# A change to a kernel

A Trainium2 kernel in raw Bass for eight cores. Each change is traced through the code before it is run; then its result is given, and at the end why.

## The inputs

The reference program's inputs, by name, type and shape, before any split over the cores:

~~~text
L0_attn_a_x: float32 [8, 512, 128]
L0_attn_a_qkv_w: float32 [384, 128]
L0_attn_a_qkv_b: float32 [384]
L0_attn_a_proj_w: float32 [128, 128]
L0_attn_a_proj_b: float32 [128]
L0_attn_b_Wq: float32 [16, 128, 64]
L0_attn_b_Wk: float32 [16, 128, 64]
L0_attn_b_Wv: float32 [16, 128, 64]
L0_attn_b_Wo: float32 [16, 64, 128]
L0_attn_b_bq: float32 [16, 64]
L0_attn_b_bk: float32 [16, 64]
L0_attn_b_bv: float32 [16, 64]
L0_attn_b_bo: float32 [128]
L0_ffn_ln_gamma: float32 [128]
L0_ffn_ln_beta: float32 [128]
L0_ffn_fc1_q: int32 [128, 512]
L0_ffn_fc1_scales: float32 [1, 512]
L0_ffn_fc1_bias: float32 [512]
L0_ffn_fc2_q: int32 [512, 128]
L0_ffn_fc2_scales: float32 [4, 128]
L0_ffn_fc2_bias: float32 [128]
~~~

## The kernel

This version passes the check below. Parts that the changes do not touch are left out, as marked.

~~~python
from contextlib import ExitStack
import numpy as np
import concourse.bass as bass
from concourse import mybir
F32 = mybir.dt.float32
F32R = mybir.dt.float32r
BF16 = mybir.dt.bfloat16
I32 = mybir.dt.int32
ALU = mybir.AluOpType
ACT = mybir.ActivationFunctionType
AX = mybir.AxisListType
CORES = 8
P = 128
D = 128
B, N = 8, 512
TT = N // P
EPS = 1e-5
HA, DA = 16, 8
HL = HA // CORES
NG = 4
GP = 4
# ... lines 22 to 29 stand in the diff
FT = FF // P
FU = 2
NU = N // FU
TU = TT // FU
SCALE_A = float(DA) ** -0.5
# ... lines 35 to 41 stand in the diff
def columns(widths, name):
    names = list(widths)
    start = sum(widths[n] for n in names[:names.index(name)])
    return slice(start, start + widths[name])
def wait(eng, sem, v):
    if v > 0:
        eng.wait_ge(sem, v)
# ... lines 49 to 71 left out
        sem = lambda n: ctx.enter_context(nc.semaphore(f"f_{n}"))
# ... lines 73 to 102 left out
def program(nc, d, out):
    with ExitStack() as ctx:
        sb = lambda n, s, t: ctx.enter_context(nc.sbuf_tensor(n, s, t))
        sem = lambda n: ctx.enter_context(nc.semaphore(n))
        BANKS = ctx.enter_context(nc.psum_tensor("bank", [P, 8, N], F32))
        bank = [BANKS[:, k, :] for k in range(8)]
        C1 = sb("first_consts", [P, sum(FIRST.values())], F32)
        C2 = sb("later_consts", [P, sum(LATER.values())], F32)
        CW = sb("wide_consts", [P, sum(WIDE.values())], F32)
        first = lambda n: C1[:, columns(FIRST, n)]
        later = lambda n: C2[:, columns(LATER, n)]
        wide = lambda n: CW[:, columns(WIDE, n)]
# ... lines 115 to 117 left out
        WO = sb("b_wo", [P, NP, P], F32)
# ... lines 119 to 129 left out
        WL = sb("b_wqk_lo", [P, NP, 2, P], F32R)
        BVW = sb("b_bv_wide", [P, NP, P], F32)
        BOV = sb("b_bo_total", [P, P], F32)
# ... lines 133 to 136 left out
        X = sb("x_own", [P, TT, P], F32)
# ... lines 138 to 150 left out
        NMW = [sb(f"a_neg_max{r}", [P, TT, P], F32) for r in R]
        PR = [sb(f"a_probs{kt}", [P, GP, N], F32) for kt in range(TT)]
# ... lines 153 to 160 left out
        Q2 = [sb(f"b_q2_{r}", [P, 2, N], F32R) for r in R]
        K2 = [sb(f"b_k2_{r}", [P, 2, N], F32R) for r in R]
# ... lines 163 to 170 left out
        XN = [XN0[:], PR[3][:, 0:2, :].rearrange("p b (t d) -> p b t d", t=TT)]
        XT = [XT0[:], PR[3][:, 2:4, :]]
        ROT = [ROT0[:], PR[2][:, 0, :]]
        LESS = [LESS0[:], PR[2][:, 1, :]]
# ... lines 175 to 185 stand in the diff
        P0, P1, P2, DS = PR[0][:, 0:2, :], PR[0][:, 2:4, 0:N - P], PR[1][:, 0:2, :], PR[1][:, 2:4, 0:N - P]
# ... lines 187 to 197 stand in the diff
        first_in = sem("first_in")
        tables_in = sem("tables_in")
# ... lines 200 to 203 left out
        arrived = [sem(f"xa_in{k}") for k in range(NG + 1)]
# ... lines 205 to 214 left out
        bias_total = sem("bias_total")
# ... lines 216 to 230 left out
        xt_copied = sem("a_xt_copied")
        qk_done = sem("a_qk_done")
        v_done = sem("a_v_done")
        rot_done = sem("a_rot_done")
        v_ready = sem("a_v_ready")
        vt_copied = sem("a_vt_copied")
        v_turned = sem("a_v_turned")
        hi_done = sem("a_hi_done")
        lo_done = sem("a_lo_done")
        sel_copied = sem("a_sel_copied")
# ... lines 241 to 249 stand in the diff
        max_added = sem("a_max_added")
        s_filled = sem("a_s_filled")
        exp_done = sem("a_exp_done")
# ... lines 253 to 256 left out
        o_done = sem("a_o_done")
        oc_turned = sem("a_oc_turned")
        oc_copied = sem("a_oc_copied")
# ... lines 260 to 276 left out
        rd_copied = [sem(f"b_rd_copied{r}") for r in R]
# ... lines 278 to 282 left out
        pairs = [(bank[7], bank[6]), (bank[0], bank[1])]
        RD_STEP = 16 * 2 * TT
# ... lines 285 to 307 stand in the diff
            return (bS if i == 0 else bM)[:, qk, :]
        def spread_bank(i):
            return bM[:, 0, :] if i == NP - 2 else bT
        @block.sync
        def _(sp):
            def load_batches(b, n):
# ... lines 314 to 328 stand in the diff
                wait(sp, z_done, i - 1)
                for h in R:
# ... lines 331 to 336 left out
            sp.dma_start(C1[:, 0:split], d["first"][:, 0:split]).then_inc(first_in, 16)
            load_batches(1, 1)
            sp.dma_start(C1[:, split:], d["first"][:, split:]).then_inc(tables_in, 16)
            load_batches(2, 2)
            load_batches(4, 2)
            sp.dma_start(CW[:], d["wide"].partition_broadcast(P)).then_inc(wide_in, 16)
            load_batches(6, 2)
            sp.dma_start(X[:], d["x_own"].rearrange("(t p) d -> p t d", p=P)).then_inc(x_in, 16)
            sp.dma_start(C2[:], d["later"]).then_inc(later_in, 16)
            sp.dma_start(Q1W[:], d["fc1_q"]).then_inc(ffn_w_in, 16)
            sp.dma_start(Q2W[:], d["fc2_q"].rearrange("(f p) n -> p f n", p=P)).then_inc(ffn_w_in, 16)
# ... lines 348 to 355 stand in the diff
                    sp.dma_start(TRI[h * DB:(h + 1) * DB, half], TRIANGLE[half * DB:(half + 1) * DB]).then_inc(halves_in, 16)
            for i in range(NP - 2):
                spread_recip(i)
            for c in range(FU):
                sp.wait_ge(F.x_new, F.count(1, c))
                sp.dma_start(out.rearrange("(t p) d -> p t d", p=P)[:, tiles_of(c), :], X[:, tiles_of(c), :])\
                    .then_inc(stored, 16)
            sp.wait_ge(stored, 16 * FU)
        @block.gpsimd
        def _(pool):
            def root(b):
                if b < B - LATE_BATCHES:
                    pool.wait_ge(a_var_done, b + 1)
                else:
                    late = b - (B - LATE_BATCHES)
                    pool.wait_ge(a_square_by_act, TT * (late + 1))
                    nc.gpsimd.tensor_scalar(a_ve[:, b], a_ve[:, b], 1.0 / D, EPS, ALU.mult, ALU.add).then_inc(a_var_by_pool, 1)
                    pool.wait_ge(a_var_by_pool, late + 1)
                nc.gpsimd.tensor_tensor(a_rstd[:, b], a_ve[:, b], MINUS_HALF[:, 0:TT], ALU.pow).then_inc(a_rstd_done, 1)
            def norm(u, batches=range(BPG)):
# ... lines 376 to 380 left out
                pool.wait_ge(a_rstd_done, BPG * (u + 1))
                for bl in batches:
                    b = u * BPG + bl
                    if u > 1:
                        pool.wait_ge(xt_turned, BEFORE[u] * BPG + bl + 1)
                    for t in range(TT):
# ... lines 387 to 396 stand in the diff
                for _ in w.shape[2:]:
                    zero = zero.unsqueeze(2)
                zero = zero.broadcast_to(list(w.shape))
                nc.gpsimd.tensor_tensor(hi, w, zero, ALU.add).then_inc(w_step, 1)
# ... lines 401 to 403 left out
            def ffn_weights():
                pool.wait_ge(ffn_w_in, 32)
                pool.wait_ge(wide_in, 16)
                nc.gpsimd.tensor_scalar(W1[:], Q1W[:], -128.0, None, ALU.add).then_inc(w_step, 1)
                nc.gpsimd.tensor_scalar(W2[:], Q2W[:], -128.0, None, ALU.add).then_inc(w_step, 1)
                nc.gpsimd.tensor_scalar(B2H[:], wide("b2"), 0.5, None, ALU.mult).then_inc(ffn_ready, 1)
                split.steps += 2
                pool.wait_ge(w_step, split.steps)
                nc.gpsimd.tensor_tensor(W1[:], W1[:], wide("fc1_s"), ALU.mult).then_inc(w_step, 1)
# ... lines 413 to 415 left out
                pool.wait_ge(w_step, split.steps)
# ... lines 417 to 420 left out
            def query_weights_hi(j):
                zero = ZERO[:].unsqueeze(2).unsqueeze(3).broadcast_to([P, 2, 2, P])
                nc.gpsimd.tensor_tensor(WH[:, j:j + 2], WQK[:, j:j + 2], zero, ALU.add).then_inc(w_step, 1)
# ... lines 424 to 430 stand in the diff
                pool.wait_ge(later_in, 16)
                for j in range(NP):
                    last = nc.gpsimd.tensor_copy(BVW[:, j, :], later("bv")[:, j:j + 1].broadcast_to([P, P]))
# ... lines 434 to 473 left out
            def bias_out(layer, c):
                pool.wait_ge(F.xn3_ready, F.count(layer, c))
                pool.wait_ge(bias_total, 1)
                nc.gpsimd.tensor_tensor(X[:, tiles_of(c), :], X[:, tiles_of(c), :],
                                        BOV[:].unsqueeze(1).broadcast_to([P, TU, P]), ALU.add).then_inc(F.x_biased, 1)
# ... lines 479 to 485 left out
            def den_first(i):
                pool.wait_ge(probs_masked, 2 * i + 1)
                wait(pool, den_done, i)
                nc.gpsimd.tensor_tensor(DS, P0[:, :, P:N], P1, ALU.add).then_inc(den_step, 1)
            def den_rest(i):
                pool.wait_ge(probs_masked, 2 * i + 2)
                for k in range(2):
                    pool.wait_ge(den_step, 3 * i + k + 1)
                    cols = slice(P + k * P, N - P)
                    nc.gpsimd.tensor_tensor(DS[:, :, cols], DS[:, :, cols], P2[:, :, k * 3 * P:k * 2 * P + 2 * P],
                                            ALU.add).then_inc(den_step, 1)
            nc.gpsimd.memset(MINUS_HALF[:], -0.5).then_inc(pool_set, 1)
# ... lines 498 to 504 stand in the diff
            for g in range(NG):
                nc.gpsimd.memset(VS[g][:, :, :, DA:DA + 1], 1.0).then_inc(v_set, 1)
            pool.wait_ge(pool_set, 2)
# ... lines 508 to 514 stand in the diff
            root(2 * BPG)
            root(2 * BPG + 1)
            norm(2)
# ... lines 518 to 524 stand in the diff
            for j in range(0, NP, 2):
# ... lines 526 to 550 left out
        def _(pe):
            def turn_x(u, bl):
                if (b := u * BPG + bl) < POOL_FROM:
# ... lines 554 to 568 stand in the diff
                        last = nc.tensor.matmul(pQK[u][k:k + 32, :], first("wqk")[:, rot * 32:(rot + 1) * 32],
                                                XT[SET[u]][:, bl, :], start=True, stop=True)
                last.then_inc(qk_done, 1)
            def project_v(u):
# ... lines 573 to 584 stand in the diff
                last.then_inc(v_turned, 1)
            def select(u, qk):
# ... lines 587 to 610 stand in the diff
                    nc.tensor.matmul(to[:, 0:2 * P], SEL[:, 0:P], SEL[:], start=True, stop=True)
# ... lines 612 to 646 stand in the diff
                                            start=(kt == 0), stop=(kt == TT - 1), skip_group_check=True)
                last.then_inc(pv_done, 1)
# ... lines 649 to 656 stand in the diff
                    last = nc.tensor.matmul(pX[m:m + 32, k * 36:(k + 1) * 36], tokens, first("sel_out"),
                                            start=True, stop=True)
# ... lines 659 to 664 stand in the diff
                    for m in range(TT):
                        rows = slice(m * ROWS, (m + 1) * ROWS)
                        last = nc.tensor.matmul(pX[rows, at:at + ROWS], ON[rows, p, :], IDENT[rows, rows],
                                                start=True, stop=True)
                last.then_inc(oc_turned, 1)
            def project_out(c):
                a, _ = F.banks[c]
# ... lines 672 to 678 stand in the diff
                    t = c + k * FU
# ... lines 680 to 682 left out
            def turn_h(layer, c):
                _, b = F.banks[c]
                pe.wait_ge(F.h_ready, F.count(layer, c))
                if layer == 0:
                    pe.wait_ge(max_reduced, UNITS)
# ... lines 688 to 713 left out
            def turn_xt(layer, c):
                _, b = F.banks[c]
# ... lines 716 to 719 left out
            def values(layer, c, k):
# ... lines 721 to 724 left out
                for half in range(2):
                    to = v_banks[c][k][half][:]
                    w = slice(half * N, (half + 1) * N)
                    if k > 0:
                        pe.wait_ge(F.v_copied, F.count(layer, c, 2 * TU, 2 * k + half - 1))
                    nc.tensor.matmul(to, XTH[:, xt], WVH[:, w], start=True, stop=False)
                    nc.tensor.matmul(to, XTH[:, xt], WVL[:, w], start=False, stop=False)
                    if half == 0:
                        pe.wait_ge(F.xt_lo, F.count(layer, c))
                    nc.tensor.matmul(to, XTL[:, xt], WVH[:, w], start=False, stop=True).then_inc(F.v_mm, 1)
            def sum_bias(j):
# ... lines 736 to 742 stand in the diff
                if i == 1:
                    pe.wait_ge(F.xt_lo, F.count(0, 1))
                elif i > 1:
# ... lines 746 to 825 left out
            def denominators(i):
                wait(pe, recip_done, i)
# ... lines 828 to 849 left out
            warm_up(2)
# ... lines 851 to 867 stand in the diff
                if (u := unit_at(k, "turn_x0")) is not None:
                    turn_x(u, 0)
                if (u := unit_at(k, "turn_x1")) is not None:
# ... lines 871 to 873 left out
                for qk in range(2):
                    if (u := unit_at(k, ("select_q", "select_k")[qk])) is not None:
                        select(u, qk)
                if (u := unit_at(k, "project_v")) is not None:
# ... lines 878 to 914 stand in the diff
                fc1_lo(0, 1, part)
            turn_xt(0, 0)
            fc2(0, 1)
            values(0, 0, 0)
# ... lines 919 to 977 left out
        def _(act):
            def copy_xt(u, bl):
                act.wait_ge(xt_turned, u * BPG + bl + 1)
                wait(act, qk_done, BEFORE[u] + 1)
                wait(act, v_done, BEFORE[u] + 1)
                nc.scalar.activation(XT[SET[u]][:, bl, :], pT[u][bl][:], ACT.Copy).then_inc(xt_copied, 1)
            def mean_late(n):
                b, t = B - LATE_BATCHES + n // TT, n % TT
                act.wait_ge(xa_in[b], 16)
                wait(act, a_mean_by_act, n - 3)
                nc.scalar.activation(OT[:, n % 4 * P:(n % 4 + 1) * P], XA[:, b, t, :], ACT.Copy, scale=-1.0 / D,
                                     accum_out=a_neg_mean[:, b, t:t + 1]).then_inc(a_mean_by_act, 1)
            def square_late(n):
                b, t = B - LATE_BATCHES + n // TT, n % TT
                act.wait_ge(a_mean_by_act, n + 1)
                wait(act, a_square_by_act, n - 3)
                nc.scalar.activation(OCT[:, n % 4 * P:(n % 4 + 1) * P], XA[:, b, t, :], ACT.Square, bias=a_neg_mean[:, b, t:t + 1],
                                     accum_out=a_ve[:, b, t:t + 1]).then_inc(a_square_by_act, 1)
            def copy_vt(u):
                act.wait_ge(v_done, u + 1)
                wait(act, v_turned, u)
                nc.scalar.activation(VT[:], pV[u][0:BPG * 32, :], ACT.Identity, bias=first("bv")[0:BPG * 32])\
                    .then_inc(vt_copied, 1)
            def high(u):
                act.wait_ge(rot_done, u + 1)
                wait(act, sel_done, 2 * (BEFORE[u] + 1))
                nc.scalar.activation(PARTS[SET[u]][0], ROT[SET[u]], ACT.Copy).then_inc(hi_done, 1)
            def less(u, qk):
                act.wait_ge(sel_done, 2 * u + qk + 1)
                wait(act, stacked, 2 * u if qk == 0 else 2 * u + 1)
# ... lines 1008 to 1023 stand in the diff
                nc.scalar.activation(OT[:], pO[:], ACT.Copy).then_inc(ot_copied, 1)
            def copy_rows(g):
                act.wait_ge(oc_turned, g + 1)
                w = BPG * ROWS
                dst = OCT[:].rearrange("p (h n) -> p h n", h=HL)[:, :, g * w:(g + 1) * w]
                nc.scalar.activation(dst, pX[:, 0:HL * w].rearrange("p (h n) -> p h n", h=HL), ACT.Copy)\
                    .then_inc(oc_copied, 1)
            def copy_ht(layer, c):
                _, b = F.banks[c]
# ... lines 1033 to 1036 left out
                nc.scalar.activation(F.HTH[c][:], b[:, 0:NU], ACT.Identity, scale=g, bias=s).then_inc(F.ht_copied, 1)
                nc.scalar.activation(F.HT[c][:], b[:, 0:NU], ACT.Identity, scale=g, bias=s).then_inc(F.ht_copied, 1)
# ... lines 1039 to 1046 left out
            def turn_hi(layer, c):
                _, b = F.banks[c]
# ... lines 1049 to 1056 left out
            def high_b(i, qk):
                dst, bias = ((QH, "bq"), (KH, "bk"))[qk]
# ... lines 1059 to 1062 left out
            def max_rows(i):
                act.wait_ge(nm_turned, i + 1)
                wait(act, st_filled, 3 * (i - 1))
                nc.scalar.activation(MX[i % 2], bT, ACT.Copy).then_inc(max_in, 1)
            def exp_b(i, part):
                act.wait_ge(st_filled, 3 * i + part + 1)
                if part == 0:
                    wait(act, b_pv, 4 * i)
                    wait(act, den_done, i)
                to, src = ((P0, bS), (P1, bL[:, :, 0:N - P]), (P2, bS))[part]
                nc.scalar.activation(to, src, ACT.Exp, scale=SCALE_B).then_inc(b_exp, 1)
            def copy_z(i):
                act.wait_ge(b_pv, TT * (i + 1))
                wait(act, wo_done, i - 1)
                nc.scalar.activation(Z[i % 2], bZ[:], ACT.Copy).then_inc(z_copied, 1)
# ... lines 1078 to 1083 left out
            start = columns(FIRST, "sel_q").start
            nc.scalar.activation(SEL[:], C1[:, start:start + 2 * P], ACT.Copy).then_inc(sel_copied, 1)
            high(0)
# ... lines 1087 to 1097 stand in the diff
                    exp_unit(k)
                if 0 <= (n := k - LAST_STATISTICS) < LATE_BATCHES * TT:
# ... lines 1100 to 1106 left out
                if (u := unit_at(k, "rotate")) is not None:
                    high(u)
                if (u := unit_at(k, "project_v")) is not None:
                    copy_vt(u)
# ... lines 1111 to 1125 stand in the diff
            for t in range(FT):
                silu(0, 1, t)
            turn_hi(0, 0)
            load_table(ACT.Exp)
# ... lines 1130 to 1132 left out
            act.wait_ge(s_filled, UNITS)
# ... lines 1134 to 1159 left out
        def _(dve):
# ... lines 1161 to 1174 left out
            def norm_a(b, tiles=range(TT)):
                u, bl = divmod(b, BPG)
# ... lines 1177 to 1182 left out
            def rotate(u):
                dve.wait_ge(qk_done, u + 1)
                wait(dve, hi_done, BEFORE[u] + 1)
                nc.vector.scalar_tensor_tensor(ROT[SET[u]], pQK[u][:], first("bqk"), first("rot"), ALU.add, ALU.mult)\
                    .then_inc(rot_done, 1)
# ... lines 1188 to 1192 left out
            def values_a(u):
                dve.wait_ge(v_turned, u + 1)
                dve.wait_ge(v_set, 2 * NG)
                src = pV[u][:, 0:TT * BPG * 32].rearrange("p (t b c) -> p t b c", t=TT, b=BPG)[:, :, :, 0:HL * DA]
                for bl in range(BPG):
                    last = nc.vector.tensor_copy(VS[u][:, :, bl * HL:(bl + 1) * HL, 0:DA],
                                                 src[:, :, bl].rearrange("p t (h d) -> p t h d", h=HL))
                last.then_inc(v_ready, 1)
            def stack(u, qk):
# ... lines 1202 to 1213 stand in the diff
                nc.vector.tensor_tensor(QS[g][:], pX[:], QS[g][:].bitcast(F32), ALU.add).then_inc(max_added, 1)
            def finish(g):
                dve.wait_ge(o_turned, 2 * g + 2)
                o = pX[:, 0:4 * 36].rearrange("p (k c) -> p k c", k=4)
                nc.vector.reciprocal(RDA[:], o[:, :, 32:36]).then_inc(o_recip, 1)
                dve.wait_ge(o_recip, g + 1)
                wait(dve, oc_turned, g)
                nc.vector.tensor_tensor(ON[:].rearrange("r h (k d) -> r k h d", d=DA),
                                        o[:, :, 0:32].rearrange("p k (h d) -> p k h d", h=GP),
                                        RDA[:].unsqueeze(3).broadcast_to([P, 4, GP, DA]), ALU.mult).then_inc(o_done, 1)
            def x_middle(c):
                a, _ = F.banks[c]
                dve.wait_ge(F.projected, F.count(0, c))
                dve.wait_ge(x_biased, 1)
                nc.vector.tensor_tensor(X[:, tiles_of(c), :], a[:, 0:NU].rearrange("p (t n) -> p t n", t=TU),
                                        X[:, tiles_of(c), :], ALU.add).then_inc(F.x_mid, 1)
# ... lines 1230 to 1266 left out
            def x_final(layer, c):
                dve.wait_ge(F.fc2_done, F.count(layer, c))
                dve.wait_ge(F.xr_ready, F.count(layer, c))
                nc.vector.scalar_tensor_tensor(X[:, tiles_of(c), :], F.out_banks[c][:, 0:NU].rearrange("p (t n) -> p t n", t=TU),
                                               0.5, F.XR[c][:], ALU.mult, ALU.add).then_inc(F.x_new, 1)
# ... lines 1272 to 1274 left out
            def turn_lo(layer, c):
                _, b = F.banks[c]
                dve.wait_ge(F.xt_hi, F.count(layer, c))
                cut = lambda tensor: tensor[:].rearrange("p (t n) -> p t n", t=TT)[:, tiles_of(c), :]
                nc.vector.tensor_tensor(cut(XTL), b[:, 0:NU].rearrange("p (t n) -> p t n", t=TU),
                                        cut(XTH).bitcast(F32), ALU.subtract).then_inc(F.xt_lo, 1)
# ... lines 1281 to 1289 stand in the diff
                    nc.vector.memset(ONE[h * DB:h * DB + 1].bitcast(F32), 1.0).then_inc(ones_set, 1)
            def low_b(i, qk):
                dst, hi, bias = ((QL, QH, "bq"), (KL, KH, "bk"))[qk]
                dve.wait_ge(b_hi, 2 * i + qk + 1)
                nc.vector.scalar_tensor_tensor(dst[i % 3], projected_b(i, qk), later(bias)[:, i:i + 1],
                                               hi[i % 3].bitcast(F32), ALU.add, ALU.subtract).then_inc(b_lo, 1)
            def reduce_b(i, part):
                dve.wait_ge(sm_filled, 3 * i + part + 1)
                if part == 0:
                    wait(dve, nm_turned, i - 1)
# ... lines 1300 to 1308 left out
            def recip_den(i):
                r = i % 2
                dve.wait_ge(den_done, i + 1)
                wait(dve, rd_copied[r], RD_STEP * (i // 2))
# ... lines 1313 to 1360 left out
            for k in range(-AHEAD, LAST_STEP):
# ... lines 1362 to 1365 left out
                if (u := unit_at(k, "values")) is not None:
                    values_a(u)
                if (u := unit_at(k - 1, "rotate")) is not None:
                    low(u)
# ... lines 1370 to 1389 stand in the diff
            unit_statistics(1, F.stats, F.stats_done)
            statistics(0, 1)
# ... lines 1392 to 1442 left out
def shape_constants():
    half = DA // 2
# ... lines 1445 to 1450 left out
    assert sin.shape[0] == 2 * half
    rot = np.concatenate([np.tile(cos, (2 * HL * BPG, 1)), np.tile(sin, (2 * HL * BPG, 1))], 0).astype(np.float32)
    sel = np.zeros((2, P, P), np.float32)
# ... lines 1454 to 1459 stand in the diff
        for dim in range(DA):
            for qk in range(2):
                for turned in range(2):
                    row = turned * 64 + bl * 32 + qk * HL * DA + hl * DA + dim
                    for term in range(3):
                        sel[qk, row, 32 * p + 1 + term * DA + dim] = 1.0
            mask[0, 32 * p + 1 + DA + dim] = -1.0
# ... lines 1467 to 1473 stand in the diff
    shared = {
        "x_all": c(i["L0_attn_a_x"]),
# ... lines 1476 to 1495 left out
    for core in range(CORES):
# ... lines 1497 to 1499 left out
        wqk = np.stack([w_own, w_own[:, :, turned]]).reshape(2 * 2 * HL * DA, D).T
        bqk = np.stack([np.broadcast_to(x.reshape(-1), (BPG, 2 * HL * DA)) for x in (b_own, b_own[:, :, turned])])
        wv = np.concatenate([w[2, own].reshape(HL * DA, D).T, np.zeros((D, 32 - HL * DA), np.float32)], 1)
        bv = np.zeros((P // 32, 32), np.float32)
        bv[:, 0:HL * DA] = b[2, own].reshape(-1)
        parts = tables | {"wqk": wqk, "wv": wv, "bqk": bqk.reshape(P, 1), "bv": bv.reshape(P, 1)}
        rows = {"bp": i["L0_attn_a_proj_b"], "b2": i["L0_ffn_fc2_bias"],
# ... lines 1507 to 1526 left out
~~~

## The check

Each version is built for the chip and then run in the instruction-level simulator with its race detector on. The run must end, and the outputs must be finite and agree with the reference within bounds. A version can fail by a data race, a semaphore race, a deadlock, NaN or inf, wrong values, a read of memory that it has not written, or a refusal by the build. The simulator fills memory that was never written with NaN and refuses most reads of bytes that still belong to an earlier tile.

## Change 1, to the kernel above

~~~diff
--- before.py
+++ after.py
@@ -22,8 +22,10 @@
 BPG = GP // HL
 ROWS = N // (P // DA)
 TOK = P // DA
-UNITS = NG * GP * TT
-AHEAD = 20
+HALF = GP // 2
+PER = HALF * TT
+UNITS = NG * PER
+AHEAD = 10
 HB, DB = 16, 64
 NP = HB // 2
 FF = 512
@@ -35,7 +37,7 @@
 SCALE_B = float(DB) ** -0.5
 MASKED = -1e30
 R = range(2)
-FIRST = {"wqk": 64, "wv": 32, "bqk": 1, "bv": 1, "mask_q": 1, "mask_k": 1, "ones_k": 1, "sel_out": 36,
+FIRST = {"wqk": 64, "wv": 32, "bqk": 1, "bv": 1, "mask_q": 1, "mask_k": 1, "ones_k": 1, "half": HALF, "sel_out": 36,
          "ident": P, "sel_q": P, "sel_k": P, "rot": N}
 LATER = {"wp": P, "gb": 2, "b1": FT, "bq": NP, "bk": NP, "bv": NP}
 WIDE = {"bp": P, "b2": P, "bo": P, "fc1_s": FF, "fc2_s": FT * P}
@@ -175,11 +177,8 @@
         PARTS = [(PARTS0[:, 0, :], PARTS0[:, 1, :]), (XTH[:], XTL[:])]
         QS = [Q1[g // 2][:, g % 2, :] for g in range(NG)]
         KS = [K1[g // 2][:, g % 2, :] for g in range(NG)]
-        KP = [[Q2[p // 2][:, p % 2, :] for p in range(GP)],
-              [K2[p // 2][:, p % 2, :] for p in range(GP)],
-              [WL[:, 2 * p:2 * p + 2].rearrange("p j q n -> p (j q n)") for p in range(GP)]]
-        KP.append(KP[0])
         slot = [t[r][:, k, :] for t in (Q1, K1, Q2, K2) for r in R for k in range(2)]
+        KP = [slot[8 + 2 * n:10 + 2 * n] for n in (2, 3, 1, 0)]
         QH, QL, KH, KL = (slot[3 * k:3 * k + 3] for k in range(4))
         MX = slot[12:14]
         ONE = slot[14][:, 0:P]
@@ -187,11 +186,13 @@
         Z = [PR[2][:, r, :] for r in R]
         RD = [PR[2][:, 2 + r, :] for r in R]
         VB = XA[:].rearrange("p b t d -> p (b t d)").rearrange("p (t e) -> p t e", t=TT)
-        pM, pS, pO, pX = [bank[0], bank[1], bank[6]], bank[2:4], bank[4], bank[5]
-        pT = [bank[2:4], bank[2:4], [bank[7], bank[7]], [bank[7], bank[7]]]
-        pQK = [bank[4], bank[2], bank[7], bank[7]]
-        pV = [bank[4], bank[4], bank[7], bank[7]]
-        pSel = [(bank[7], bank[5]), (bank[3], bank[2]), (bank[7], bank[7]), (bank[7], bank[7])]
+        pO, pX = bank[4], bank[5]
+        max_slots = [BANKS[:, 0:2, :], BANKS[:, 6:8, :]]
+        score_slots = [BANKS[:, 2:4, :], BANKS[:, 0:2, :]]
+        pT = [bank[2:4], bank[2:4], bank[2:4], [pX, pX]]
+        pQK = [bank[4], bank[2], bank[4], pX]
+        pV = [bank[4], bank[4], pX, pX]
+        pSel = [(bank[7], bank[5]), (bank[3], bank[2]), (pX, pX), (pX, pX)]
         SET = [0, 1, 0, 0]
         BEFORE = [-1, -1, 0, 2]
         bM, bS, bL, bO, bZ, bT, bD = BANKS[:, 0:2, :], BANKS[:, 2:4, :], BANKS[:, 6:8, :], bank[4], bank[5], bank[6], bank[7]
@@ -241,9 +242,7 @@
         sel_done = sem("a_sel_done")
         less_done = sem("a_less_done")
         stacked = sem("a_stacked")
-        pairs_set = sem("a_pairs_set")
-        pairs_in = sem("a_pairs_in")
-        pair_copied = sem("a_pair_copied")
+        padded = sem("a_padded")
         max_filled = sem("a_max_filled")
         max_reduced = sem("a_max_reduced")
         max_turned = sem("a_max_turned")
@@ -285,23 +284,46 @@
         F = FeedForward(nc, ctx, RAW, pairs, (bank[4], bank[2]))
         v_banks = [[pairs[0], pairs[0]], [(bZ, bO), (bZ, bO)]]
         block = ctx.enter_context(nc.Block())
-        STEPS = {'turn_x0': {2: -10, 3: 8}, 'turn_x1': {2: -7, 3: 11}, 'project': {1: -18, 2: -5, 3: 13}, 'rotate': {1: -18, 2: -5, 3: 12}, 'project_v': {0: -18, 1: -13, 2: -2, 3: 14}, 'turn_v': {0: -15, 1: -9, 2: -2, 3: 15}, 'values': {0: -15, 1: -9, 2: -2, 3: 14}, 'select_q': {1: -14, 2: 0, 3: 17}, 'select_k': {1: -12, 2: 4, 3: 20}}
-        LAST_STATISTICS = -AHEAD + 2
+        STEPS = {
+            "turn_x0": {2: -4, 3: 5}, "turn_x1": {2: -3, 3: 6},
+            "project": {1: -9, 2: -2, 3: 8},
+            "rotate": {1: -9, 2: -2, 3: 8},
+            "project_v": {0: -9, 1: -8, 2: 0, 3: 13},
+            "turn_v": {0: -7, 1: -6, 2: 1, 3: 14},
+            "values": {0: -7, 1: -6, 2: 1, 3: 14},
+            "select_q": {1: -7, 2: 2, 3: 9}, "select_k": {1: -6, 2: 3, 3: 11},
+        }
+        TURN = -1
+        PAD = 1
+        OUT = 10
+        ROWS_TURN = 12
+        LAST_STATISTICS = -AHEAD + 1
         LATE_BATCHES = 3
-        LAST_STEP = UNITS + 9
+        LAST_STEP = UNITS + 6
         POOL_FROM = 3
-        BIAS = {UNITS + 3: range(0, 3), UNITS + 5: range(3, NP)}
-        FILL = {UNITS + 7: 6}
-        FFN_STEP = 41
+        BIAS = {UNITS + 1: range(0, 3), UNITS + 3: range(3, NP)}
+        FILL = {UNITS + 4: 6}
+        FFN_STEP = 24
         def unit_at(k, stage):
             return next((u for u, step in STEPS[stage].items() if step == k), None)
         def at_step(k, offset):
-            g, rest = divmod(k - offset, GP * TT)
+            g, rest = divmod(k - offset, PER)
             return g if rest == 0 and 0 <= g < NG else None
-        def after_group(k, steps):
-            return at_step(k, (20 if k >= UNITS else 22) + steps)
-        def score_bank(n):
-            return pS[n % 2] if n < UNITS - GP * TT else (*pS, *pM[0:2])[n % 4]
+        def score_slot(n):
+            return score_slots[0] if n < UNITS - AHEAD else score_slots[n % 2]
+        def turning_freed(k):
+            uses = [(-AHEAD - 1, stacked, 2)]
+            uses += [(g * PER + TURN, max_added, g + 1) for g in range(NG)]
+            uses += [(g * PER + OUT, o_done, g + 1) for g in range(NG)]
+            uses += [(g * PER + ROWS_TURN, oc_copied, g + 1) for g in range(NG)]
+            for u in range(2, NG):
+                uses += [(STEPS["project_v"][u], vt_copied, u + 1), (STEPS["turn_v"][u], v_ready, u + 1),
+                         (STEPS["select_q"][u], stacked, 2 * u + 1), (STEPS["select_k"][u], stacked, 2 * u + 2)]
+            u = NG - 1
+            uses += [(STEPS["turn_x0"][u], xt_copied, BPG * u + 1), (STEPS["turn_x1"][u], xt_copied, BPG * u + 2),
+                     (STEPS["project"][u], rot_done, u + 1)]
+            assert len({step for step, *_ in uses}) == len(uses)
+            return max((use for use in uses if use[0] < k), key=lambda use: use[0])[1:]
         def max_banks(i, part):
             return (bL, bS, bL)[part] if i == 0 else bM
         def projected_b(i, qk):
@@ -314,15 +336,6 @@
                 src = d["x_all"][b:b + n].rearrange("b (p t) d -> p b (t d)", t=TT)
                 dst = XA[:, b:b + n].rearrange("p b t d -> p b (t d)")
                 sp.dma_start(dst, src).then_inc(xa_in[b], 16)
-            def copy_pairs(g):
-                sp.wait_ge(stacked, 2 * g + 2)
-                if g < 3:
-                    sp.wait_ge(pairs_set, g + 1)
-                else:
-                    sp.wait_ge(s_filled, GP * TT)
-                for p in range(GP):
-                    rows = slice(32 * p, 32 * p + 32)
-                    sp.dma_start(KP[g][p][rows].bitcast(F32), KS[g][rows].bitcast(F32)).then_inc(pairs_in, 16)
             def spread_recip(i):
                 r = i % 2
                 sp.wait_ge(recip_done, i + 1)
@@ -348,8 +361,6 @@
             sp.dma_start(WV[:], d["wv_b"]).then_inc(b_w_in, 16)
             sp.dma_start(WO[:], d["wo"].rearrange("(j r) n -> r j n", r=P)).then_inc(b_w_in, 16)
             sp.dma_start(WQK[:], d["wqk_b"]).then_inc(b_w_in, 16)
-            for g in range(1, NG):
-                copy_pairs(g)
             sp.wait_ge(masks_set, 6)
             for half in R:
                 for h in R:
@@ -387,10 +398,6 @@
                         last = nc.gpsimd.tensor_scalar(XN[SET[u]][:, bl, t, :], XA[:, b, t, :], a_neg_mean[:, b, t:t + 1],
                                                        a_rstd[:, b, t:t + 1], ALU.add, ALU.mult)
                     last.then_inc(xn_by_pool, 1)
-            def pairs_zero(g):
-                for p in range(GP):
-                    last = nc.gpsimd.memset(KP[g][p].bitcast(F32), 0.0)
-                last.then_inc(pairs_set, 1)
             def split(w, hi, lo, done):
                 n = split.steps = split.steps + 1
                 zero = ZERO[:]
@@ -424,7 +431,6 @@
             def query_weights_lo(j):
                 split.steps += 1
                 pool.wait_ge(w_step, split.steps)
-                pool.wait_ge(s_filled, 3 * GP * TT)
                 nc.gpsimd.tensor_tensor(WL[:, j:j + 2], WQK[:, j:j + 2], WH[:, j:j + 2].bitcast(F32), ALU.subtract)\
                     .then_inc(wqk_ready, 1)
             def spread_bias():
@@ -498,7 +504,6 @@
             nc.gpsimd.memset(ZERO[:], 0.0).then_inc(pool_set, 1)
             for r in R:
                 nc.gpsimd.memset(NMW[r][:], 0.0).then_inc(nm_set, 1)
-            pairs_zero(0)
             for g in range(NG):
                 nc.gpsimd.memset(VS[g][:], 0.0).then_inc(v_set, 1)
             pool.wait_ge(v_set, NG)
@@ -508,7 +513,6 @@
             for b in range(BPG):
                 root(b)
             pool.wait_ge(xn_ready, BPG)
-            pairs_zero(1)
             for b in range(BPG, 2 * BPG):
                 root(b)
             norm(1, range(1, BPG))
@@ -518,7 +522,6 @@
             bias_x()
             for b in range(3 * BPG, B):
                 root(b)
-            pairs_zero(2)
             norm(3)
             ffn_weights()
             value_weights()
@@ -554,15 +557,21 @@
                     pe.wait_ge(xn_ready, b + 1)
                 else:
                     pe.wait_ge(xn_by_pool, b - POOL_FROM + 1)
-                if u == 1 or u > 1 and bl == 1:
-                    pe.wait_ge(xt_copied, bl + 1 if u == 1 else u * BPG + 1)
-                elif u > 1:
-                    pe.wait_ge(stacked, 2 * u if u == 3 else 1)
+                if u == 1:
+                    pe.wait_ge(xt_copied, bl + 1)
+                elif u == 2:
+                    pe.wait_ge(stacked, 4)
+                elif u == 3:
+                    pe.wait_ge(*turning_freed(STEPS[("turn_x0", "turn_x1")[bl]][u]))
                 for t in range(TT):
                     last = nc.tensor.transpose(pT[u][bl][:, t * P:(t + 1) * P], XN[SET[u]][:, bl, t, :], IDENT)
                 last.then_inc(xt_turned, 1)
             def project(u):
                 pe.wait_ge(xt_copied, BPG * (u + 1))
+                if u == 2:
+                    pe.wait_ge(v_ready, 2)
+                elif u == 3:
+                    pe.wait_ge(*turning_freed(STEPS["project"][u]))
                 for rot in range(2):
                     for bl in range(BPG):
                         k = (rot * BPG + bl) * 32
@@ -573,12 +582,16 @@
                 pe.wait_ge(rot_done, u + 1)
                 if u == 1:
                     pe.wait_ge(v_ready, 1)
+                elif u > 1:
+                    pe.wait_ge(*turning_freed(STEPS["project_v"][u]))
                 for bl in range(BPG):
                     last = nc.tensor.matmul(pV[u][32 * bl:32 * bl + 32, :], first("wv"), XT[SET[u]][:, bl, :],
                                             start=True, stop=True)
                 last.then_inc(v_done, 1)
             def turn_v(u):
                 pe.wait_ge(vt_copied, u + 1)
+                if u > 1:
+                    pe.wait_ge(*turning_freed(STEPS["turn_v"][u]))
                 w = BPG * 32
                 for t in range(TT):
                     last = nc.tensor.transpose(pV[u][:, t * w:(t + 1) * w], VT[:, t * P:(t + 1) * P], IDENT[0:w, 0:w])
@@ -587,24 +600,22 @@
                 pe.wait_ge(hi_done, u + 1)
                 pe.wait_ge(lo_done, u + 1)
                 pe.wait_ge(sel_copied, 1)
-                if u > 1 and qk == 0:
-                    pe.wait_ge(v_ready, u + 1)
-                elif u > 1:
-                    pe.wait_ge(stacked, 2 * u + 1)
+                if u > 1:
+                    pe.wait_ge(*turning_freed(STEPS[("select_q", "select_k")[qk]][u]))
                 rows = SEL[:, qk * P:(qk + 1) * P]
                 for part in range(2):
                     last = nc.tensor.matmul(pSel[u][qk][:], rows, PARTS[SET[u]][part],
                                             start=(part == 0), stop=(part == 1))
                 last.then_inc(sel_done, 1)
             def max_unit(n):
-                g, p, qt = n // (GP * TT), n // TT % GP, n % TT
-                wait(pe, max_reduced, n - 2)
+                g, a, qt = n // PER, n // TT % HALF, n % TT
+                wait(pe, max_reduced, n - 1)
+                pe.wait_ge(padded, HALF * g + a + 1)
                 tokens = slice(qt * P, (qt + 1) * P)
-                if g == 0:
-                    pe.wait_ge(pair_copied, p + 1)
-                else:
-                    pe.wait_ge(pairs_in, 16 * GP * g)
-                nc.tensor.matmul(pM[n % 3][:], QS[g][:, tokens], KP[g][p], start=True, stop=True).then_inc(max_filled, 1)
+                for h in R:
+                    rows = slice(h * 2 * 32, (h + 1) * 2 * 32)
+                    last = nc.tensor.matmul(max_slots[n % 2][:, h, :], QS[g][rows, tokens], KP[g][a][rows], start=True, stop=True)
+                last.then_inc(max_filled, 1)
             def keep_busy(n, to):
                 pe.wait_ge(sel_copied, 1)
                 for _ in range(n):
@@ -612,35 +623,34 @@
             def warm_up(n):
                 pe.wait_ge(nm_set, 2)
                 for _ in range(n):
-                    nc.tensor.matmul(pM[2][:, 0:P], NMW[0][:, 0, :], NMW[0][:, 0, :], start=True, stop=True)
+                    nc.tensor.matmul(bank[6][:, 0:P], NMW[0][:, 0, :], NMW[0][:, 0, :], start=True, stop=True)
             def turn_max(g):
-                pe.wait_ge(max_reduced, (g + 1) * GP * TT)
-                wait(pe, max_added, g)
-                wait(pe, oc_copied, g - 1)
+                pe.wait_ge(max_reduced, (g + 1) * PER)
+                pe.wait_ge(*turning_freed(g * PER + TURN))
                 for qt in range(TT):
                     last = nc.tensor.transpose(pX[:, qt * P:(qt + 1) * P], NMW[g % 2][:, qt, :], IDENT)
                 last.then_inc(max_turned, 1)
             def score_unit(n):
-                g, kt, p = n // (GP * TT), n // GP % TT, n % GP
+                g, kt, a = n // PER, n // HALF % TT, n % HALF
                 pe.wait_ge(max_added, g + 1)
-                if n < 2:
-                    pe.wait_ge(stacked, 4)
-                if n < UNITS - GP * TT + 2:
-                    wait(pe, exp_done, n - 1)
-                elif n < UNITS - GP * TT + 4:
+                if n == 0:
+                    pe.wait_ge(xt_copied, 3 * BPG)
+                if n <= UNITS - AHEAD:
+                    wait(pe, exp_done, n)
+                elif n == UNITS - AHEAD + 1:
                     pe.wait_ge(max_reduced, UNITS)
                 else:
-                    pe.wait_ge(exp_done, n - 3)
-                if g == 0:
-                    pe.wait_ge(pair_copied, GP)
-                else:
-                    pe.wait_ge(pairs_in, 16 * GP * g)
-                nc.tensor.matmul(score_bank(n)[:], KP[g][p][:, kt * P:(kt + 1) * P], QS[g], start=True, stop=True)\
-                    .then_inc(s_filled, 1)
+                    pe.wait_ge(exp_done, n - 1)
+                for h in R:
+                    rows = slice(h * 2 * 32, (h + 1) * 2 * 32)
+                    last = nc.tensor.matmul(score_slot(n)[:, h, :], KP[g][a][rows, kt * P:(kt + 1) * P], QS[g][rows],
+                                            start=True, stop=True)
+                last.then_inc(s_filled, 1)
             def pv(g, kt):
-                pe.wait_ge(exp_done, (g * TT + kt + 1) * GP)
+                pe.wait_ge(exp_done, (g * TT + kt + 1) * HALF)
                 if kt == 0:
                     pe.wait_ge(v_ready, max(g + 1, 2))
+                    pe.wait_ge(rot_done, max(g + 1, 3))
                     wait(pe, ot_copied, g)
                 for p in range(GP):
                     last = nc.tensor.matmul(pO[32 * p:32 * p + 32, :], VS[g][:, kt, p, :], PR[kt][:, p, :],
@@ -649,8 +659,7 @@
             def turn_out(g, half):
                 if half == 0:
                     pe.wait_ge(ot_copied, g + 1)
-                    pe.wait_ge(max_added, min(g + 2, NG))
-                    wait(pe, oc_copied, g)
+                    pe.wait_ge(*turning_freed(g * PER + OUT))
                 for j in range(half * TOK // 2, (half + 1) * TOK // 2):
                     m, k = 32 * (j % 4), j // 4
                     tokens = OT[:, j % TT * P + k:(j % TT + 1) * P:TOK // TT]
@@ -659,6 +668,7 @@
                 last.then_inc(o_turned, 1)
             def turn_rows(g):
                 pe.wait_ge(o_done, g + 1)
+                pe.wait_ge(*turning_freed(g * PER + ROWS_TURN))
                 for p in range(GP):
                     bl, hl = divmod(p, HL)
                     at = (hl * BPG + bl) * ROWS
@@ -672,7 +682,7 @@
                 pe.wait_ge(oc_copied, NG // FU * (c + 1))
                 pe.wait_ge(later_in, 16)
                 if c == 0:
-                    pe.wait_ge(stacked, 2 * NG)
+                    pe.wait_ge(max_reduced, UNITS)
                 else:
                     pe.wait_ge(exp_done, UNITS)
                 for k in range(TU):
@@ -736,7 +746,7 @@
                 pe.wait_ge(bias_wide, 1)
                 pe.wait_ge(b_w_in, 48)
                 pe.wait_ge(exp_done, UNITS)
-                nc.tensor.matmul(pS[1][:, 0:P], BVW[:, j, :], WO[:, j, :], start=(j == 0), stop=(j == NP - 1))\
+                nc.tensor.matmul(bank[3][:, 0:P], BVW[:, j, :], WO[:, j, :], start=(j == 0), stop=(j == NP - 1))\
                     .then_inc(bias_sum, 1)
             def project_b(i, qk):
                 pe.wait_ge(wqk_ready, i // 2 + 1)
@@ -851,17 +861,17 @@
             turn_x(0, 1)
             warm_up(3)
             project(0)
-            keep_busy(20, pM[2])
+            keep_busy(20, bank[6])
             select(0, 0)
             select(0, 1)
             turn_x(1, 0)
-            keep_busy(6, pM[2])
+            keep_busy(6, bank[6])
             turn_x(1, 1)
-            keep_busy(10, pM[2])
+            keep_busy(10, bank[6])
             for k in range(-AHEAD, LAST_STEP):
                 if k + AHEAD < UNITS:
                     max_unit(k + AHEAD)
-                if k < -4:
+                if k < -2:
                     keep_busy(2, pX)
                 if 0 <= k < UNITS:
                     score_unit(k)
@@ -878,37 +888,37 @@
                     project_v(u)
                 if (u := unit_at(k, "turn_v")) is not None:
                     turn_v(u)
-                if (g := at_step(k, -3)) is not None:
+                if (g := at_step(k, TURN)) is not None:
                     turn_max(g)
                 for kt in range(TT):
-                    if (g := at_step(k, 6 + 4 * kt)) is not None:
+                    if (g := at_step(k, 2 + HALF * kt)) is not None:
                         pv(g, kt)
-                if (g := after_group(k, 0)) is not None:
+                if (g := at_step(k, OUT)) is not None:
                     for half in range(2):
                         turn_out(g, half)
-                if (g := after_group(k, 3)) is not None:
+                if (g := at_step(k, ROWS_TURN)) is not None:
                     turn_rows(g)
                 if k in BIAS:
                     for j in BIAS[k]:
                         sum_bias(j)
                 if k in FILL:
-                    keep_busy(FILL[k], pS[0])
-                if k == FFN_STEP + 2:
+                    keep_busy(FILL[k], bank[2])
+                if k == FFN_STEP:
                     project_out(0)
-                if k == FFN_STEP + 10:
+                if k == FFN_STEP + 4:
                     turn_h(0, 0)
-                if k == FFN_STEP + 14:
+                if k == FFN_STEP + 6:
                     fc1_hi(0, 0, 0)
                     fc1_lo(0, 0, 0)
-                if k == FFN_STEP + 16:
+                if k == FFN_STEP + 7:
                     fc1_hi(0, 0, 1)
                     fc1_lo(0, 0, 1)
             fc2(0, 0, range(0, 2))
             project_out(1)
             fc2(0, 0, range(2, FT))
-            keep_busy(8, pS[0])
+            keep_busy(8, bank[2])
             turn_h(0, 1)
-            keep_busy(8, pS[0])
+            keep_busy(8, bank[2])
             for part in range(2):
                 fc1_hi(0, 1, part)
             for part in range(2):
@@ -1008,16 +1018,15 @@
                 bias = first("ones_k") if qk else 0.0
                 nc.scalar.activation(LESS[SET[u]].bitcast(F32R), pSel[u][qk][:], ACT.Identity,
                                      scale=first(("mask_q", "mask_k")[qk]), bias=bias).then_inc(less_done, 1)
-            def copy_pair(p):
-                act.wait_ge(stacked, 2)
-                act.wait_ge(pairs_set, 1)
-                rows = slice(32 * p, 32 * p + 32)
-                nc.scalar.activation(KP[0][p][rows], KS[0][rows].bitcast(F32), ACT.Copy).then_inc(pair_copied, 1)
+            def pad(g, a):
+                act.wait_ge(stacked, 2 * g + 2)
+                nc.scalar.activation(KP[g][a], KS[g].bitcast(F32), ACT.Identity, scale=first("half")[:, a:a + 1], bias=0.0)\
+                    .then_inc(padded, 1)
             def exp_unit(n):
-                g, kt, p = n // (GP * TT), n // GP % TT, n % GP
+                g, kt, a = n // PER, n // HALF % TT, n % HALF
                 act.wait_ge(s_filled, n + 1)
                 wait(act, pv_done, (g - 1) * TT + kt + 1)
-                nc.scalar.activation(PR[kt][:, p, :], score_bank(n)[:], ACT.Exp, scale=SCALE_A).then_inc(exp_done, 1)
+                nc.scalar.activation(PR[kt][:, a:a + HALF + 1:HALF, :], score_slot(n), ACT.Exp, scale=SCALE_A).then_inc(exp_done, 1)
             def copy_out(g):
                 act.wait_ge(pv_done, (g + 1) * TT)
                 wait(act, o_turned, 2 * g)
@@ -1087,11 +1096,9 @@
             less(0, 0)
             less(0, 1)
             copy_xt(1, 0)
-            copy_pair(0)
-            copy_pair(1)
+            for a in range(HALF):
+                pad(0, a)
             copy_xt(1, 1)
-            copy_pair(2)
-            copy_pair(3)
             load_table(ACT.Exp)
             for k in range(-AHEAD, LAST_STEP):
                 if 0 <= k < UNITS:
@@ -1111,15 +1118,18 @@
                 for qk in range(2):
                     if (u := unit_at(k, ("select_q", "select_k")[qk])) is not None:
                         less(u, qk)
-                if (g := at_step(k, 18)) is not None:
+                if (u := unit_at(k - PAD, "select_k")) is not None:
+                    for a in range(HALF):
+                        pad(u, a)
+                if (g := at_step(k, PER)) is not None:
                     copy_out(g)
-                if (g := after_group(k, 4)) is not None:
+                if (g := at_step(k, ROWS_TURN + 1)) is not None:
                     copy_rows(g)
-                if k == FFN_STEP + 11:
+                if k == FFN_STEP + 4:
                     copy_ht(0, 0)
-                if k == UNITS:
+                if k == UNITS - 1:
                     load_table(ACT.Silu)
-                if k == UNITS + 3:
+                if k == UNITS + 1:
                     for t in range(FT):
                         silu(0, 0, t)
             copy_ht(0, 1)
@@ -1202,12 +1212,12 @@
                 dve.wait_ge(less_done, 2 * u + qk + 1)
                 nc.vector.tensor_tensor((QS, KS)[qk][u][:], pSel[u][qk][:], LESS[SET[u]], ALU.add).then_inc(stacked, 1)
             def reduce_unit(n):
-                g, p, qt = n // (GP * TT), n // TT % GP, n % TT
+                g, a, qt = n // PER, n // TT % HALF, n % TT
                 dve.wait_ge(max_filled, n + 1)
-                if p == 0 and qt == 0:
+                if a == 0 and qt == 0:
                     wait(dve, max_turned, g - 1)
                     dve.wait_ge(nm_set, 2)
-                nc.vector.tensor_reduce(NMW[g % 2][:, qt, 32 * p:32 * p + 1], pM[n % 3][:], AX.X, ALU.max, negate=True)\
+                nc.vector.tensor_reduce(NMW[g % 2][:, qt, 32 * a:P:32 * HALF], max_slots[n % 2], AX.X, ALU.max, negate=True)\
                     .then_inc(max_reduced, 1)
             def add_max(g):
                 dve.wait_ge(max_turned, g + 1)
@@ -1281,9 +1291,9 @@
             def total_bias():
                 dve.wait_ge(bias_sum, NP)
                 dve.wait_ge(wide_in, 16)
-                nc.vector.tensor_tensor(BOV[:], pS[1][:, 0:P], wide("bo"), ALU.add).then_inc(bias_total, 1)
+                nc.vector.tensor_tensor(BOV[:], bank[3][:, 0:P], wide("bo"), ALU.add).then_inc(bias_total, 1)
             def set_ones():
-                dve.wait_ge(s_filled, 2 * GP * TT)
+                dve.wait_ge(s_filled, 2 * PER)
                 nc.vector.memset(ONE.bitcast(F32), 0.0).then_inc(ones_set, 1)
                 dve.wait_ge(ones_set, 1)
                 for h in R:
@@ -1370,20 +1380,20 @@
                 for qk in range(2):
                     if (u := unit_at(k - 1, ("select_q", "select_k")[qk])) is not None:
                         stack(u, qk)
-                if (g := at_step(k, -3)) is not None:
+                if (g := at_step(k, TURN)) is not None:
                     add_max(g)
-                if (g := after_group(k, 1)) is not None:
+                if (g := at_step(k, OUT)) is not None:
                     finish(g)
-                if k == FFN_STEP + 3:
+                if k == FFN_STEP:
                     x_middle(0)
                     unit_statistics(0, F.stats, F.stats_done)
                     statistics(0, 0)
-                if k == FFN_STEP + 8:
+                if k == FFN_STEP + 3:
                     norm_h(0, 0)
                     norm_x(0, 0)
-                if k == FFN_STEP + 12:
+                if k == FFN_STEP + 5:
                     split_h(0, 0)
-                if k == FFN_STEP + 14:
+                if k == FFN_STEP + 6:
                     set_ones()
             total_bias()
             x_middle(1)
@@ -1454,6 +1464,7 @@
     mask = np.zeros((2, P, 1), np.float32)
     ones = np.zeros((P, 1), np.float32)
     out = np.zeros((P, GP * DA + GP), np.float32)
+    half_mask = np.stack([np.arange(P) // 32 % HALF == a for a in range(HALF)], 1).astype(np.float32)
     for p in range(GP):
         bl, hl = divmod(p, HL)
         ones[32 * p] = 1.0
@@ -1467,7 +1478,7 @@
             mask[1, 32 * p + 1 + 2 * DA + dim] = -1.0
             out[32 * p + dim, p * DA + dim] = 1.0
         out[32 * p + DA, GP * DA + p] = 1.0
-    return {"rot": rot, "sel_q": sel[0], "sel_k": sel[1], "mask_q": mask[0], "mask_k": mask[1], "ones_k": ones,
+    return {"rot": rot, "sel_q": sel[0], "sel_k": sel[1], "mask_q": mask[0], "mask_k": mask[1], "ones_k": ones, "half": half_mask,
             "sel_out": out, "ident": np.eye(P, dtype=np.float32)}
 def lay_out(i):
     c = np.ascontiguousarray
~~~

### Trace

1. Hunks in order.
- Constants: `HALF=2`, `PER=8`, `UNITS=32`, `AHEAD=10`; table `FIRST` gains `half`, 2 columns.
- `KP` becomes four pairs of entries of `slot`. PSUM names: `max_slots` on banks 0,1 and 6,7; `score_slots` on 2,3 and 0,1; `pT`, `pQK`, `pV`, `pSel` remapped.
- Semaphore `padded` replaces `pairs_set`, `pairs_in`, `pair_copied`.
- `STEPS`, `TURN`, `OUT`, `ROWS_TURN`, `FFN_STEP` and `turning_freed` are new or changed.
- SP loses `copy_pairs`; Pool loses `pairs_zero` and one `s_filled` wait.
- PE: new waits in `turn_x`, `project`, `project_v`, `turn_v`, `select`; `max_unit` and `score_unit` issue two matmuls of 64 rows; `turn_max`, `pv`, `turn_out`, `turn_rows`, `project_out`, the fill-in matmuls and the loop are retimed.
- ACT: `pad` replaces `copy_pair`; `exp_unit` covers two banks. DVE: `reduce_unit` covers two banks; steps retimed.
- Host: `half_mask`.

2. `half`: is the mask right? `np.arange(P) // 32 % 2 == a` gives 1 on blocks p=a and p=a+2. `pad` multiplies `KS[g]` by that column, so rows of h=0 keep p=a and rows of h=1 keep p=a+2. `reduce_unit` writes columns `32*a:128:64`, which are 32a and 32a+64, two values for two banks. `exp_unit` writes `PR[kt][:, a:a+3:2, :]`, groups a and a+2. The mapping is consistent. `half` is a [P,1] scale operand, which ScalarE takes.

3. `KP`: `slot` has 16 entries: Q1 0-3, K1 4-7, Q2 8-11, K2 12-15. `(2,3,1,0)` gives 12:14, 14:16, 10:12, 8:10. None lies in `QS` (0-3) or `KS` (4-7), and the four pairs are disjoint. Each is written in full by `pad`, so the lost memsets leave no unwritten rows, and `padded >= HALF*g+a+1` guards each read in `max_unit`.

4. Max slots: unit n reuses the slot of n-2 and waits `max_reduced >= n-1`, which covers units 0..n-2. n=2 waits for 1, n=31 for 30. The two row tiles write different banks (0 and 1, or 6 and 7), as the Trainium skill's page on PSUM requires of different row tiles.

5. Score slots: n=0..22 use banks 2,3 with `exp_done >= n`. n=23 uses 0,1 and waits `max_reduced >= 32`; the last max unit is issued at k=21. n=24 waits for 23 exponentials, which include n=22, the last user of its slot. Closed.

6. `turning_freed`: does its assert refuse the build? Steps: -11; -1,7,15,23; 10,18,26,34; 12,20,28,36; u=2: 0,1,2,3; u=3: 13,14,9,11,5,6,8. All 24 are distinct, and `LAST_STEP=38` reaches 36 and `copy_rows` at 37. The assert holds.

7. Before the loop: `select(0,0)` writes bank 7 and `select(0,1)` bank 5. `max_unit(1)` writes bank 7, behind `padded`, which needs `stacked >= 2`, so both readings are over. `keep_busy(2, pX)` in steps -10 to -3 comes after `max_unit(0)` and its `padded` wait, and the first `turn_max` is at k=-1. No conflict on bank 5.

8. Now bank 4 in the prologue: `pQK[0]`, `pV[0]`, `pV[1]` and `pQK[2]` are all bank 4. The steps are `"project_v": {0: -9, 1: -8, ...}`, `"turn_v": {0: -7, 1: -6, ...}`, `"values": {0: -7, 1: -6, ...}`. Previously they were -18,-13 / -15,-9 / -15,-9, so `turn_v(0)` at -15 preceded `project_v(1)` at -13. Does the new order still satisfy the wait inside `project_v`?

9. PE by hand.
- k=-9: `project_v(0)` waits `rot_done >= 1`, writes bank 4, and increments `v_done` to 1. ACT's `copy_vt(0)` raises `vt_copied` to 1.
- k=-8: `unit_at(-8, "project_v")` is 1. `project_v(1)` runs `if u == 1: pe.wait_ge(v_ready, 1)`.
- k=-7: `turn_v(0)` would be issued, the first `v_turned` increment.

10. Who can raise `v_ready`? Its increment is in `values_a(u)`: `last.then_inc(v_ready, 1)`, preceded by `dve.wait_ge(v_turned, u + 1)`. For u=0 this needs `v_turned >= 1`. `v_turned` is incremented by `turn_v`, called in the PE loop at `unit_at(k, "turn_v")`. The lines printed before the loop (`turn_x`, `warm_up`, `project(0)`, `keep_busy`, `select`) contain no `turn_v`.

11. Could PE get past the wait to `turn_v(0)`? The wait sits in PE's instruction stream ahead of it. The Trainium skill's TensorE page lets PE pull only LDWEIGHTS forward and keeps matmuls in program order, so it offers no way to run a later step's matmuls past a semaphore wait. PE at k=-8 waits for `v_ready`; DVE at k=-7 waits in `values_a(0)` for `v_turned`; PE has not issued `turn_v(0)`. The cycle is closed on every schedule. ACT also stops, in `copy_vt(1)` at k=-8, on `v_done >= 2`.

12. Does anything fail earlier? PE up to k=-8 runs max units 0 to 2, `project(1)` in bank 2 and `project_v(0)`. `project(1)` waits `xt_copied >= 4`, which also covers the reading of bank 2 by `copy_xt(1,0)`. The operands of 64 rows start at partitions 0 and 64, legal starts, and each output fits one bank. The two-bank reads by ACT resemble `exp_b`'s form; nothing printed points to a refusal. Some lines of the DVE loop are left out and could move only where `reduce_unit` stands, not the cycle.

13. Weighing: slots, masks and the assert hold. The certain fault is the placement of `project_v(1)` at -8, before `turn_v(0)` at -7, with a wait that needs the latter. The forecast is that the run stops with PE on `v_ready` and DVE on `v_turned`.

Verdict before the run: it deadlocks (chance of passing: 3 in 100).

### Result

The version deadlocked.

~~~text
DeadlockException: Deadlock detected!
simulate(): machine quiescent with 17 timeline(s) still parked — deadlock:
  Core 0: DVE waits for PE, PE waits for DVE.
  Core 0: DVE is stuck at I-2900 (TensorReduce, kernel.py:1220): a_max_filled (Sem150) is 3 and must be >= 4. PE I-528 (Matmult, kernel.py:617) would add 1, but comes 4 instructions after I-523, where PE is stuck; 28 more instructions would add to it.
  Core 0: PE is stuck at I-523 (Matmult, kernel.py:588): a_v_ready (Sem140) is 0 and must be >= 1. DVE I-2904 (TensorCopy, kernel.py:1208) would add 1, but comes 3 instructions after I-2900, where DVE is stuck; 3 more instructions would add to it.
  Core 0: PL is stuck at I-170 (TensorScalarPtr, kernel.py:383): a_square_by_act (Sem129) is 1 and must be >= 4. ACT I-2324 (Activation, kernel.py:1004) would add 1, but comes 3 instructions after I-2319, where ACT is stuck; 10 more inst
~~~

## Trying a fix

Step 9's cycle: PE I-523, in `project_v(1)`, needs `a_v_ready` 1; DVE I-2900 needs `a_max_filled` 4 before `values_a(0)`. The PL line is cut. Order `turn_v(0)` first. Likewise at 13, `copy_vt(3)` precedes the `copy_rows(0)` that `project_v(3)` awaits through `oc_copied`.

~~~diff
--- before.py
+++ after.py
@@ -289,7 +289,7 @@
             "project": {1: -9, 2: -2, 3: 8},
             "rotate": {1: -9, 2: -2, 3: 8},
-            "project_v": {0: -9, 1: -8, 2: 0, 3: 13},
-            "turn_v": {0: -7, 1: -6, 2: 1, 3: 14},
-            "values": {0: -7, 1: -6, 2: 1, 3: 14},
+            "project_v": {0: -9, 1: -6, 2: 0, 3: 13},
+            "turn_v": {0: -7, 1: -5, 2: 1, 3: 14},
+            "values": {0: -7, 1: -5, 2: 1, 3: 14},
             "select_q": {1: -7, 2: 2, 3: 9}, "select_k": {1: -6, 2: 3, 3: 11},
         }
@@ -1124,5 +1124,5 @@
                 if (g := at_step(k, PER)) is not None:
                     copy_out(g)
-                if (g := at_step(k, ROWS_TURN + 1)) is not None:
+                if (g := at_step(k, ROWS_TURN)) is not None:
                     copy_rows(g)
                 if k == FFN_STEP + 4:
~~~

`turn_v(0)` at -7 now precedes `project_v(1)` at -6, and `values_a(1)` at -5 still precedes `project(2)` at -2. ACT issues `copy_rows(0)` at 12, so `oc_copied` reaches 1 before `copy_vt(3)` blocks at 13. The steps used by `turning_freed` for units 2 and 3 stay distinct. The left-out loop lines and feed-forward banks are the remaining risk: another order fault or race could still show there, though the printed waits close. Chance of passing: 77 in 100.

The patched version passed the check.

The run confirms the two hunks together, though not on a chip; neither was tested alone. The patch cures both orders and adds no wait. It gives up some lead: `project_v(1)` comes two steps later and `turn_v(1)` one, nearer `project(2)`, and ACT may wait in `copy_rows` for the same step's `turn_rows`. By the printed code the second could also be mended by placing ACT's `copy_rows` call above its `copy_vt` call (not run).

## Why change 1 failed

The rule comes from the code: each stream stays behind its wait, so a wait's producer chain may need nothing later on the waiting engine. The old steps met it. For the second cycle, the old `project_v(3)` had no wait on `oc_copied`; `turning_freed` added one, against ACT's order. By the Trainium skill's TensorE page MATMULs keep program order. A chip would therefore hang too (not run).

The trace in hindsight. The forecast of a deadlock with PE on `v_ready` was right. Steps 8 to 10 decided it. Step 11 is false in "DVE at k=-7 waits in `values_a(0)` for `v_turned`": DVE stops earlier, in the TensorReduce of `reduce_unit(3)`. Step 13 repeats the error in its forecast of "DVE on `v_turned`".

Step 6 tested the steps of `turning_freed` only for being distinct, and the trace did not look for a second cycle. At k=13 ACT runs `copy_vt(3)`, which needs `v_done` 4, before `copy_rows(0)`, while PE's `project_v(3)` first waits for `oc_copied` 1. By the code this is a second deadlock (not run by itself); the patched version lacks it, since `copy_rows` moved to `ROWS_TURN`. The failing run never reached the score slots of step 5; the passing run of the patched version agrees with what steps 2 to 6 say of masks, slots and the assert.

To carry over. When a step table shared by several engines is compressed, list each engine's calls in order within and across steps, and check for every wait that its producer chain needs no later call on the waiting engine, including calls placed later in the same step.
